# A change to a kernel

A Trainium2 kernel in raw Bass. Each change is traced through the code before it is run; then its result is given, and at the end why.

## The inputs

The reference program's inputs, by name, type and shape:

~~~text
x: float32 [4, 512, 256]
ctx_1024: float32 [4, 1024, 256]
mask_1x1xSxS2_ik0: int32 [1, 1, 512, 1024]
L0_attn_w_qkv: float32 [256, 3072]
L0_attn_w_o: float32 [1024, 256]
L0_attn_log_p: float32 [16, 1, 1]
L0_attn_log_a: float32 [16, 1, 1]
L0_attn_w1: float32 [32, 32]
L0_attn_b1: float32 [32]
L0_attn_w2: float32 [32, 16]
L0_attn_b2: float32 [16]
L0_xattn_Wq: float32 [256, 256]
L0_xattn_Wk: float32 [256, 256]
L0_xattn_Wv: float32 [256, 256]
L0_xattn_Wo: float32 [256, 256]
L0_xattn_bo: float32 [256]
L0_ffn_Wq: float32 [256, 512]
L0_ffn_Wk: float32 [256, 512]
L0_ffn_Ws: float32 [256, 40]
L0_ffn_Wd: float32 [256, 40]
L0_ffn_Wv: float32 [5, 256, 64]
L0_ffn_Wo: float32 [5, 64, 256]
L1_attn_W_qkv: float32 [768, 256]
L1_attn_W_o: float32 [256, 256]
L1_xattn_w_q: float32 [256, 256]
L1_xattn_b_q: float32 [256]
L1_xattn_w_k: float32 [256, 256]
L1_xattn_b_k: float32 [256]
L1_xattn_w_v: float32 [256, 256]
L1_xattn_b_v: float32 [256]
L1_xattn_w_o: float32 [256, 256]
L1_xattn_b_o: float32 [256]
L1_ffn_gate_w: float32 [32, 256]
L1_ffn_gate_bias: float32 [32]
L1_ffn_w_gate: float32 [32, 128, 256]
L1_ffn_w_up: float32 [32, 128, 256]
L1_ffn_w_down: float32 [32, 256, 128]
L1_ffn_sh_gate: float32 [256, 256]
L1_ffn_sh_up: float32 [256, 256]
L1_ffn_sh_down: float32 [256, 256]
~~~

## The kernel

This version passes the check below. Parts that the changes do not touch are left out, as marked.

~~~python
import itertools
import numpy as np
import concourse.bass as bass
from concourse import mybir
from contextlib import ExitStack
F32 = mybir.dt.float32
BF16 = mybir.dt.bfloat16
I32 = mybir.dt.int32
U32 = mybir.dt.uint32
ALU = mybir.AluOpType
ACT = mybir.ActivationFunctionType
AX = mybir.AxisListType
P = 128
B, S, DM = 4, 512, 256
NI = S // P
KD = DM // P
CTX = 1024
# ... lines 18 to 40 left out
    def link(self, ins):
        self.n += 1
        ins.then_inc(self.sem, 1)
        self.eng.wait_ge(self.sem, self.n)
# ... lines 45 to 50 left out
class Steps:
# ... lines 52 to 60 left out
    def end_round(self, sems=()):
        if self.clears:
            clear_all(self.eng, sems)
        self.end()
        while self.k % NBARS:
            self.end()
class Attn16:
# ... lines 68 to 78 left out
        self.step = 2 if rope else 1
# ... lines 80 to 108 left out
        return sum(len(self.pairs_at(x)) for x in range(t))
    def slot_order(self):
        ns, lead = self.ns, 4
        rate = 2 * ns // self.half
        tiles = [("s", h, e) for h in range(NH) for e in range(ns)]
        order, ends, at = list(tiles[:2 * ns + lead]), [], 2 * ns + lead
# ... lines 115 to 126 left out
    def rows_after(self, t):
        def ready(t):
            return sum(self.tile_slot[h, self.ns - 1] < self.slots_to[t] for h in range(NH)) if t >= 0 else 0
        return range(ready(t - 1) if t > 0 else 0, ready(t))
NH = 16
HD = 16
NE, NSH = 32, 2
WARM_LN, WARM_T, WARM_STACK = 22, 6, 3
WARM_ROUND, WARM_CLEAR = 12, 8
WARM_HEAD, WARM_ROW = 4, 3
WARM_BLOCKS = 40
TOPK = 8
# ... lines 139 to 147 stand in the diff
CE = Attn16("E", CTX, False, True, False, True)
CFG = {"B": CB, "D": CD, "E": CE}
QPART = [0, 0, 0, 1, 1, 2]
KPART = [0, 1, 2, 0, 1, 0]
# ... lines 152 to 154 left out
GROUP_AT = {8 * t + first: 3 * t + gr for t in range(2) for gr, (first, _) in enumerate(HEAD_GROUPS)}
# ... lines 156 to 158 left out
def y_tile(ps, stage, i):
    if stage == "C":
        return ps[:, 2 + i, 0:Y_COLS]
    return ps[:, 7 - i // 2, (i % 2) * Y_COLS:(i % 2 + 1) * Y_COLS]
EARLY = {"A": [3, 2, 1], "B": [0, 1], "C": [0, 1, 2], "D": [0, 1], "E": [0, 1]}
def decoder(nc, io, out, rounds=B):
    ctx = ExitStack()
    with ctx:
        def sb(name, shape, dt=F32):
            return ctx.enter_context(nc.sbuf_tensor(name, shape, dt))
# ... lines 169 to 172 left out
        counting = []
        x = sb("x", [P, NI, DM])
        xn = sb("xn", [P, NI, ROW])
        xnT = sb("xnT", [P, KD, S])
        ctxT = sb("ctxT", [P, KD, CTX])
# ... lines 178 to 183 left out
        mnegT = sb("mnegT", [P, CTX // P, S], BF16)
        live = sb("live", [P, S])
# ... lines 186 to 191 left out
        cosD = sb("cosD", [P, S])
        sinD = sb("sinD", [P, S])
        boB = sb("boB", [P, DM])
        bvE = sb("bvE", [P, DM])
        boE = sb("boE", [P, DM])
        ones = sb("ones_row", [1, P])
# ... lines 198 to 204 stand in the diff
        before_last = sb("before_last", [P, NE])
        slot8 = sb("slot8", [P, NI, TOPK], U32)
        table = sb("table", [P, 2, 2], I32)
# ... lines 208 to 217 left out
        cosA = sb("cosA", [P, S])
        sinA = sb("sinA", [P, S])
        WCOLS = 3712
        wbuf = sb("wbuf", [P, 2, WCOLS])
        ps = ctx.enter_context(nc.psum_tensor("ps", [P, 8, BANK], F32))
        bars = [ctx.enter_context(nc.semaphore(f"phase{k}")) for k in range(NBARS)]
        setup_loaded = ctx.enter_context(nc.semaphore("setup_loaded"))
        setup_dve = ctx.enter_context(nc.semaphore("setup_dve"))
        setup_pool_sem = ctx.enter_context(nc.semaphore("setup_pool"))
        setup_pe_sem = ctx.enter_context(nc.semaphore("setup_pe"))
        setup_act = ctx.enter_context(nc.semaphore("setup_act"))
        ctx_loaded = sem("ctx_loaded")
        x_stored = ctx.enter_context(nc.semaphore("x_stored"))
# ... lines 231 to 246 left out
        sm = {}
        for c in CFG:
            if c in STAGES:
                for n in ("proj", "cast", "val", "split", "v_mm", "v_up", "v_zero", "k_ones", *(f"stack_in{gr}" for gr in GROUP_AT.values()), "slot_mm", "slot_free",
                          "m_parts", "m_mm", "m_row", "st_mm", "exp", "pv", "o_up", "recip", "y_mm"):
                    sm[c, n] = sm["B", n] if c == "D" and "B" in STAGES else sem(f"{n}_{c}")
# ... lines 253 to 280 left out
        def W(stage, first, cols):
            return wbuf[:, slot_of[stage], first:first + cols]
        def ln_stats(ch, rows, var, early=()):
# ... lines 284 to 290 left out
        def ln_scaled(dve, ch, rows, powered, n, done, to=xn):
# ... lines 292 to 295 left out
            for i in range(NI):
                nc.vector.tensor_scalar(to[:, i, 0:DM], rows(i), mv[:, i, 0:1], rstd[:, i:i + 1],
                                        ALU.subtract, ALU.mult).then_inc(done, 1)
        def add_residual(stage, i, start):
            nc.tensor.matmul(y_tile(ps, stage, i), ident[:, :], x[:, i, :], start=start, stop=False, skip_group_check=(stage != "C"))
        def ln_dve(dve, ch, n, before):
# ... lines 302 to 305 left out
            rows = lambda i: y_tile(ps, before, i)
# ... lines 307 to 318 left out
        def next_pool(pool):
            pool.wait_ge(next_var, 1)
            nc.gpsimd.tensor_tensor(rstd[:, :], mv[:, :, 1], half[:, :], ALU.pow).then_inc(next_pow, 1)
# ... lines 322 to 343 left out
        def a16_sp(sp, c):
            m = M16
            g = lambda n: sm[c.name, n]
            sp.dma_start(m["KS"][KR:KST, :, :].rearrange("p h n -> p (h n)").bitcast(mybir.dt.uint16), io["k_unit"].partition_broadcast(3)).then_inc(g("k_ones"), 16)
            for kind, t, gr in c.moves:
                n = S if kind == "q" else c.nk
                stack, parts, order = (m["QS"], m["QP"], QPART) if kind == "q" else (m["KS"], m["KP"], KPART)
# ... lines 351 to 353 left out
                for r, a in enumerate(order):
                    sp.dma_start(stack[HD * r:HD * (r + 1), 8 * t + first:8 * t + first + width, 0:n],
                                 parts[HD * first:HD * (first + width), a, t, 0:n]).then_inc(g(f"stack_in{3 * t + gr}"), 16)
        def a16_pool(pool, ch, c):
            vp = M16["VP"][:, 0:c.nj, :, :].rearrange("p j h d -> p (j h) d")
            ch.link(nc.gpsimd.memset(vp[:, :, HD:32], 0.0))
            nc.gpsimd.memset(vp[:, :, HD:HD + 1], 1.0).then_inc(sm[c.name, "v_zero"], 1)
        def a16_pe(pe, c, n):
# ... lines 362 to 371 left out
            def project(e):
                kind, t, f = c.tiles[e]
# ... lines 374 to 417 left out
            pe.wait_ge(g("val"), len(c.tiles))
# ... lines 419 to 540 left out
            for i in range(NI):
                nc.tensor.matmul(y_tile(ps, c.name, i), m["ON"][3][:, i * P:(i + 1) * P],
                                 W(c.name, wo + 3 * DM, DM), start=False, stop=True, skip_group_check=True).then_inc(g("y_mm"), 1)
        def a16_act(act, c, n):
            m = M16
            g = lambda s: sm[c.name, s]
            def val(e):
                kind, t, f = c.tiles[e]
# ... lines 549 to 558 left out
                if c.masked:
                    nc.scalar.activation(o, ps[:, c.bank(e), :], ACT.Identity, bias=(bqE if kind == "q" else bkE)[:, t:t + 1]).then_inc(g("val"), 1)
# ... lines 561 to 609 left out
        def a16_dve(dve, ch, c):
            m = M16
            g = lambda s: sm[c.name, s]
            def parts(dst, src, rest, last_sem, cast=False):
# ... lines 614 to 617 left out
                nc.vector.tensor_tensor(dst(2), rest, dst(1), ALU.subtract).then_inc(last_sem, 1)
            for k, e in enumerate(c.split_order):
                kind, t, f = c.tiles[e]
# ... lines 621 to 655 left out
            for k, slot in enumerate(c.slots):
# ... lines 657 to 661 left out
                elif slot[0] == "den":
# ... lines 663 to 666 left out
                    nc.vector.tensor_copy(m["rqs"][:, :, :, :], spread(m["rq"][:, :, :], 3, [P, NI, 4, 32])).then_inc(g("recip"), 1)
# ... lines 668 to 673 left out
                if c.name in x_biased and k == c.tile_slot[NH - 1, c.ns - 1]:
                    bo = boB if c.name == "B" else boE
                    nc.vector.tensor_tensor(x[:, :, :], x[:, :, :], spread(bo[:, :], 1, [P, NI, DM]), ALU.add).then_inc(x_biased[c.name], 1)
# ... lines 677 to 681 left out
        EXTRA = {}
        SETUP_MORE = {}
        def named(prefix, *names):
            if prefix in STAGES:
                for n in names:
                    sm[prefix, n] = sem(f"{n}_{prefix}")
        def spread(ap, axis, shape):
            return ap.unsqueeze(axis).broadcast_to(shape)
# ... lines 690 to 749 left out
        def c_pe(pe, _, n, st):
            m = MC
            g = lambda s: sm["C", s]
            pe.wait_ge(w_loaded["C"], 16)
# ... lines 754 to 770 left out
                    last = nc.tensor.matmul(ps[:, 5 + x % 3, :], W("C", base + 512 * k, P), xnT[:, k, :],
                                            start=(k == 0), stop=(k == KD - 1))
# ... lines 773 to 806 left out
            def back(q):
# ... lines 808 to 890 left out
        def mix(ch, part, i, done):
# ... lines 892 to 902 left out
            nc.vector.tensor_tensor(m["V"][:, i, h0 * CW:(h0 + nh) * CW], half[:, 0, :], by[:, 4, :], ALU.add).then_inc(sm["C", "v_up"], 1)
            ch.eng.wait_ge(sm["C", "v_up"], done)
# ... lines 905 to 913 left out
                    ch.link(nc.gpsimd.tensor_tensor(t, m["at"][:, q % 2, :, :].rearrange("p i (h k) -> p i h k", h=2), pick, ALU.mult))
# ... lines 915 to 920 left out
        def c_dve(dve, ch, n, st):
# ... lines 922 to 952 left out
                return nc.vector.tensor_tensor(m["at"][:, q % 2, i, :].rearrange("p (h k) -> p h k", h=2),
                                               ps[:, 6 + q % 2, i * P:(i + 1) * P].rearrange("p (h k) -> p h k", h=2),
                                               spread(m["rden"][:, i, 2 * q:2 * q + 2], 2, [P, 2, CW]), ALU.mult)
# ... lines 956 to 1002 left out
            for i in EARLY["C"]:
                dve.wait_ge(g("y_mm"), i + 1)
                last = nc.vector.bn_stats(out=st6[:, i, :], in_=y_tile(ps, "C", i))
            ch.link(last)
            dve.wait_ge(g("y_mm"), NI)
# ... lines 1008 to 1016 stand in the diff
            m["sc"] = sb2("f_sc", [P, NI, NE])
            m["sb"] = sb2("f_sb", [P, NI, NE])
            m["mb"] = sb2("f_mb", [P, NI, NE])
            m["rp"] = sb2("f_rp", [P, NI, NE])
# ... lines 1021 to 1023 left out
            m["c1"] = sb2("f_c1", [P, NI * 128])
            m["c2"] = sb2("f_c2", [P, NI * 128])
            m["gs"] = sb2("f_gs", [P, NI, 8])
            m["gm"] = sb2("f_gm", [P, NI, 8])
# ... lines 1028 to 1033 stand in the diff
            return m
        MF = scope(f_mem)
        ahead = sem("ahead")
        ahead_x = sem("ahead_x")
        def load_next_x(sp, b, signal):
            sp.dma_start(M1["x"][:, :, :], io["x"][bass.ds(b, 1), :, :].rearrange("o (t p) d -> p (o t) d", p=P)).then_inc(signal, 16)
        def load_ahead(sp, b, x_signal, signal):
            load_next_x(sp, b, x_signal)
            sp.dma_start(M1["w"][:, :, :], io["wA"].rearrange("(k p) c -> p k c", p=P)).then_inc(signal, 16)
            sp.dma_start(M1["wo"][:, :, :], io["woA"].rearrange("(k p) c -> p k c", p=P)).then_inc(signal, 16)
        def f_sp(sp, b, last):
            for e in range(NSH):
                sp.dma_start(MF["w"][:, e, :], io["wF"][e]).then_inc(w_in[e], 16)
# ... lines 1047 to 1053 left out
        def f_pe(pe, _, n, st):
# ... lines 1055 to 1075 left out
            def ranks():
                pe.wait_ge(g("chosen"), 1)
# ... lines 1078 to 1092 left out
        def f_act(act, _, n, st):
            m = MF
            g = lambda s: sm["F", s]
# ... lines 1096 to 1102 left out
        def f_dve(dve, ch, n, st):
            m = MF
            g = lambda s: sm["F", s]
            f2 = lambda t: m[t][:, :, :]
# ... lines 1107 to 1114 stand in the diff
            ch.link(nc.vector.tensor_tensor(f2("sb"), f2("sc"), spread(gateB[:, :], 1, [P, NI, NE]), ALU.add))
            by4 = m["sb"][:, :, :].rearrange("p i (g e) -> p (i g) e", e=4)
            c = lambda t, k: m[t][:, 0:NI * 8 * k * k if k == 4 else NI * 64].rearrange("p (a e f) -> p a e f", e=k, f=k)
            top_mask(ch, by4, NI * 8, 4, 2, c("c1", 4), c("c2", 4), m["m4"][:, :, :])
# ... lines 1119 to 1123 left out
            ch.link(nc.vector.tensor_tensor(m["mb"][:, :, :].rearrange("p i (g e) -> p (i g) e", e=4), by4,
                                            spread(m["gm"][:, :, :].rearrange("p i g -> p (i g)"), 2, [P, NI * 8, 4]), ALU.mult))
# ... lines 1126 to 1128 left out
            for i in range(NI):
                last = nc.vector.match_replace(m["rp"][:, i, :], m["t8"][:, i, :], m["mb"][:, i, :], -1e30)
            ch.link(last)
            ch.link(nc.vector.tensor_tensor(f2("rp"), f2("rp"), f2("mb"), ALU.is_lt))
            nc.vector.tensor_copy(m["cb"][:, :, :], f2("rp")).then_inc(g("chosen"), 1)
# ... lines 1134 to 1136 left out
            ch.link(nc.vector.tensor_reduce(m["sum"][:, :], f2("mb"), AX.X, ALU.add))
            ch.link(nc.vector.tensor_scalar(m["sum"][:, :], m["sum"][:, :], 1e-20, None, ALU.add))
            ch.link(nc.vector.reciprocal(m["sum"][:, :], m["sum"][:, :]))
            ch.link(nc.vector.tensor_tensor(f2("mb"), f2("mb"), spread(m["sum"][:, :], 2, [P, NI, NE]), ALU.mult))
            ch.link(nc.vector.tensor_scalar(weight, f2("mb"), 2.5, None, ALU.mult))
            ln_scaled(dve, ch, lambda i: M1["x"][:, i, :], next_pow, 0, next_xn, m["xnA"])
            dve.wait_ge(g("down"), NSH)
            for h in range(2):
                rows = x[:, 2 * h:2 * h + 2, :]
                nc.vector.tensor_tensor(rows, rows, ps[:, 6 + h, :].rearrange("p (i c) -> p i c", i=2), ALU.add)
            dve.wait_ge(g("rank_mm"), 1)
            ch.link(nc.vector.tensor_tensor(key, ps[:, 4, 0:NI * NE].rearrange("p (i e) -> p i e", i=NI), spread(taken[:, :], 1, [P, NI, NE]), ALU.add))
            ch.link(nc.vector.tensor_copy(before_last[:, :], taken[:, :]))
            ch.link(nc.vector.tensor_tensor(taken[:, :], taken[:, :], ps[:, 4, NI * NE:(NI + 1) * NE], ALU.add))
            nc.vector.tensor_scalar(ends[:, :], taken[:, :], -1.0, None, ALU.add)
            ch.link(nc.vector.tensor_tensor(key, key, f2("rp"), ALU.mult))
            for i in range(NI):
# ... lines 1154 to 1166 stand in the diff
        LATE = (0, 1, 2, 3, 4, 19, 20)
        def g_mem(sb2):
            m = {}
            m["xb"] = sb2("g_xb", [P, RX - XSLOTS, ROW])
            m["xT"] = sb2("g_xT", [P, RT, KD, P])
            m["si"] = sb2("g_si", [P, 2, P])
            m["h"] = sb2("g_h", [P, RH, P])
            m["hT"] = sb2("g_hT", [P, 2, P])
# ... lines 1175 to 1202 stand in the diff
        def g_sp(sp):
            g = lambda s: sm["G", s]
            m = MG
# ... lines 1206 to 1211 stand in the diff
                if b == NFULL:
# ... lines 1213 to 1239 stand in the diff
            def turn_x(b):
                pe.wait_ge(g(f"x_in{b % RX}"), 16 * (b // RX + 1))
                if b >= 2:
                    pe.wait_ge(g("xt_up"), b - 1)
                for k in range(KD):
                    last = nc.tensor.transpose(ps[:, b % 2, k * P:(k + 1) * P], x_block(b)[:, k * P:(k + 1) * P], ident[:, :])
                last.then_inc(g("xt_mm"), 1)
            def up(b, e):
# ... lines 1248 to 1250 left out
                for k in range(KD):
                    last = nc.tensor.matmul(ps[:, 2 + b % 2, 0:2 * P], m["xT"][:, b % RT, k, :],
                                            m["W"][:, bass.ds(e, 1), 2 * P * k:2 * P * (k + 1)].rearrange("p o c -> p (o c)"),
                                            start=(k == 0), stop=(k == KD - 1))
                last.then_inc(g("gu_mm"), 1)
            def turn_h(b):
# ... lines 1257 to 1259 left out
                nc.tensor.transpose(ps[:, 4 + b % 2, 0:P], m["h"][:, b % RH, :], ident[:, :]).then_inc(g("ht_mm"), 1)
            def down(b, e):
                pe.wait_ge(g("ht_up"), b + 1)
                if b >= 2:
                    pe.wait_ge(g("y_up"), b - 1)
# ... lines 1265 to 1269 left out
            pe.wait_ge(experts_in, 16 * (NE - len(LATE)))
            pe.wait_ge(g("late_in"), 16 * len(LATE))
            pe.wait_ge(g("tables"), 1)
# ... lines 1273 to 1285 left out
        def g_act(act):
            g = lambda s: sm["G", s]
            m = MG
            for b in range(-AHEAD_T, NBLOCK):
                t, u = b + AHEAD_T, b + AHEAD_U
                if t < NBLOCK:
                    act.wait_ge(g("xt_mm"), t + 1)
                    if t >= RT:
                        act.wait_ge(g("gu_mm"), t - RT + 1)
                    nc.scalar.activation(m["xT"][:, t % RT, :, :], ps[:, t % 2, 0:DM].rearrange("p (k c) -> p k c", k=KD), ACT.Copy).then_inc(g("xt_up"), 1)
# ... lines 1296 to 1305 left out
        def g_dve(dve):
            g = lambda s: sm["G", s]
            m = MG
# ... lines 1309 to 1311 left out
            size, start, onward = (w[:, 2 * NE * k:2 * NE * (k + 1)] for k in (1, 2, 3))
# ... lines 1313 to 1315 left out
            part, at, second = (w[:, 28 * NE + 2 * k:28 * NE + 2 * k + 2] for k in range(3))
            steps16 = spread(moeC[:, NE:NE + 16], 1, [P, NE, 16])
            number = moeC[:, NE + 16:NE + 18]
            nc.vector.tensor_tensor(had, before_last[:, :], moeC[:, 0:NE], ALU.subtract)
            ch.link(nc.vector.tensor_tensor(has, taken[:, :], moeC[:, 0:NE], ALU.subtract))
            ch.link(nc.vector.tensor_scalar(had, had, P - 0.5, None, ALU.subtract))
            ch.link(nc.vector.tensor_tensor(full, spread(had, 2, [P, NE, 16]), steps16, ALU.is_gt))
# ... lines 1323 to 1330 stand in the diff
            ch.link(nc.vector.tensor_tensor(onward, onward, size, ALU.subtract))
            before = size
            for n, step in enumerate((1, 2, 4, 8, 16, 32)):
                into = run[n % 2]
                nc.vector.tensor_copy(into[:, 0:step], before[:, 0:step])
                ch.link(nc.vector.tensor_tensor(into[:, step:2 * NE], before[:, step:2 * NE], before[:, 0:2 * NE - step], ALU.add))
                before = into
            ch.link(nc.vector.tensor_tensor(past, spread(before, 1, [P, 2, 2 * NE]), spread(number, 2, [P, 2, 2 * NE]), ALU.is_le))
            ch.link(nc.vector.tensor_reduce(part, past, AX.X, ALU.add))
            ch.link(nc.vector.tensor_tensor(past, past, spread(onward, 1, [P, 2, 2 * NE]), ALU.mult))
            ch.link(nc.vector.tensor_reduce(at, past, AX.X, ALU.add))
            nc.vector.tensor_scalar(second, part, NE - 0.5, -1.0 * NE, ALU.is_gt, ALU.mult)
# ... lines 1343 to 1349 stand in the diff
                if u < NBLOCK:
                    dve.wait_ge(g("silu"), u + 1)
                    if u >= RH:
                        dve.wait_ge(g("ht_mm"), u - RH + 1)
                    nc.vector.tensor_tensor(m["h"][:, u % RH, :], m["si"][:, u % 2, :], ps[:, 2 + u % 2, P:2 * P], ALU.mult).then_inc(g("hid"), 1)
# ... lines 1355 to 1370 stand in the diff
        SA_R = [4, 2, 1, 1]
        CH_R = [8, 4, 4, 4]
        CHUNKS = [(i, r) for i in A_TI for r in range(0, AQ, CH_R[i])]
# ... lines 1374 to 1378 left out
        sk = [nc.dram_tensor(f"scores{i}", (AU * AH, AQ * (i + 1) * P), F32, kind="Internal").ap() for i in range(NI)]
# ... lines 1380 to 1424 left out
        VALUES_AT = [[0, 0], [0, 0, 1, 1], [0, 0, 1, 1, 2, 2, 3, 3], [0, 1, 2, 3, 4, 4, 5, 5]]
        def turn_banks():
            after = [[] for _ in range(NU + 4)]
            for c in range(NCHUNK):
# ... lines 1429 to 1433 left out
                if TILE_END[i] == c:
                    at = [units[-1] + 1 + d for d in VALUES_AT[i]]
# ... lines 1436 to 1448 left out
        def load_ctx(sp, b):
            sp.dma_start(ctxT[:, :, :], io["ctxT"][bass.ds(b, 1), :, :].rearrange("o (k p) j -> p (o k) j", p=P)).then_inc(ctx_loaded, 16)
        def a_sp(sp, b, n, st):
            g = lambda s: sm["A", s]
            def store(hq, k):
                i = A_TI[k]
                L = (i + 1) * P
                sp.wait_ge(g("s_up"), NI * hq + k + 1)
                rows = sk[i].rearrange("(u h) (q j) -> h q u j", u=AU, q=AQ)
                for hh in range(4):
                    sp.dma_start(rows[4 * hq + hh], M2["Ss"][i][:, hh * L:(hh + 1) * L]).then_inc(g(f"out{i}"), 16)
            def stored(i):
# ... lines 1461 to 1489 left out
        def a_pe(pe, _, n, st):
# ... lines 1491 to 1493 left out
            def project(e):
# ... lines 1495 to 1497 left out
                kind, hf = divmod(r, 2)
# ... lines 1499 to 1526 left out
            def up(k):
                c, q0 = A_UNITS[k]
                i, r, _, L = chunk(c)
                R = SA_R[i]
# ... lines 1531 to 1534 left out
                def scored(e, b):
                    rows = slice(32 * e, 32 * e + 32)
# ... lines 1537 to 1539 left out
                def distant(e, b, q):
                    rows = slice(32 * e, 32 * e + 32)
# ... lines 1542 to 1544 left out
                tiles = list(itertools.product(range(4), range(2)))
# ... lines 1546 to 1566 left out
            def down(k):
# ... lines 1568 to 1573 left out
                for e in range(4):
                    for b in range(2):
                        rows = slice(64 * b, 64 * b + 64)
# ... lines 1577 to 1579 left out
            def turn(y, c, k):
                _, _, _, L = chunk(c)
# ... lines 1582 to 1637 left out
        def a_act(act, _, n, st):
            g = lambda s: sm["A", s]
            m = M2
            for hq in range(NI):
                for k in range(NI):
                    i = A_TI[k]
                    L = (i + 1) * P
# ... lines 1645 to 1653 left out
            def weights(c):
                _, _, R, L = chunk(c)
# ... lines 1656 to 1674 left out
        def a_dve(dve, ch, n, st):
# ... lines 1676 to 1691 left out
            dve.wait_ge(x_stored, 16)
            ch.link(nc.vector.tensor_copy(x[:, :, :], m["x"]))
            def refined(k):
# ... lines 1695 to 1698 left out
                for b in range(2):
                    first = q0 + b * R
                    rows = fin(c)[:, first * L:(first + R) * L]
                    nc.vector.tensor_tensor(rows, rows, ps[:, A_DOWN + b, 0:R * L], ALU.add).then_inc(g("mixed"), 1)
# ... lines 1703 to 1712 left out
            def normal(c):
                _, _, R, L = chunk(c)
# ... lines 1715 to 1757 left out
        def more_sp(sp):
            sp.dma_start(gateW[:, :, :], io["gateW"].rearrange("(k p) e -> p k e", p=P)).then_inc(setup_loaded, 16)
            sp.dma_start(gateB[:, :], io["gateB"].partition_broadcast(P)).then_inc(x_stored, 16)
            sp.dma_start(w1A[:, :, :], io["w1A"].rearrange("p (a c) -> p a c", a=2)).then_inc(setup_loaded, 16)
            for t, n in ((w2A, "w2A"), (b1A, "b1A"), (cosA, "cosA"), (sinA, "sinA"), (MK["lp"][:, 0:1], "lp"),
                         (MK["lp"][:, 1:2], "la"), (MK["b2"][:, 0:1], "b2"), (MK["dist"], "dist"), (MK["ahead"], "ahead"),
                         (moeC, "moeC"), (MK["tri"], "tri")):
                sp.dma_start(t if len(n) == 2 else t[:, :], io[n]).then_inc(setup_loaded, 16)
        def more_dve(dve):
            m = MK
            n = [0]
            def link(ins):
                n[0] += 1
                ins.then_inc(kt_dve, 1)
                dve.wait_ge(kt_dve, n[0])
# ... lines 1773 to 1778 left out
            dve.wait_ge(kt_act, 3)
            nc.vector.tensor_scalar(m["kt"][:, :], m["kt"][:, :], m["e"][:, 0:1], None, ALU.mult).then_inc(kt_ready, 1)
            dve.wait_ge(kt_ready, 1)
# ... lines 1782 to 1789 stand in the diff
            m = MK
            act.wait_ge(kt_dve, 2)
            nc.scalar.activation(m["la"][:, :], m["e"][:, :], ACT.Exp).then_inc(kt_act, 1)
# ... lines 1793 to 1801 left out
        SETUP_MORE.update(sp=more_sp, pool=more_pool, dve=more_dve, act=more_act)
        def setup_mem(sb2):
            return dict(mi=sb2("mi", [P, NI, CTX], I32), mt=sb2("mt", [P, CTX // P, S], I32), dg=sb2("dg", [P, S]),
                        ones=sb2("ones", [P, P]), cf=sb2("cf", [P, 2, P]), mm=sb2("mm", [P, NI]))
        SU = scope(setup_mem)
        def setup_sp(sp):
            sp.dma_start(SU["mi"][:, :, :], io["mask"].rearrange("(i p) j -> p i j", p=P)).then_inc(setup_loaded, 16)
            sp.dma_start(SU["mt"][:, :, :], io["maskT"].rearrange("(j p) i -> p j i", p=P)).then_inc(setup_loaded, 16)
            for t, n in ((cosD, "cosD"), (sinD, "sinD"), (bqE, "bqE"), (bkE, "bkE")):
                sp.dma_start(t[:, :], io[n]).then_inc(setup_loaded, 16)
            for t, n in ((boB, "boB"), (bvE, "bvE"), (boE, "boE")):
                sp.dma_start(t[:, :], io[n].partition_broadcast(P)).then_inc(setup_loaded, 16)
# ... lines 1814 to 1829 left out
        def setup_vector(dve):
# ... lines 1831 to 1838 left out
            dve.wait_ge(setup_loaded, N_SETUP * 16)
            nc.vector.tensor_scalar(mneg[:, :, :], SU["mi"][:, :, :], 0.0, MASKED, ALU.is_equal, ALU.mult).then_inc(setup_dve, 1)
            nc.vector.tensor_scalar(mnegT[:, :, :], SU["mt"][:, :, :], 0.0, MASKED, ALU.is_equal, ALU.mult).then_inc(setup_dve, 1)
            dve.wait_ge(setup_dve, 2)
            nc.vector.tensor_reduce(SU["mm"][:, :], mneg[:, :, :], AX.X, ALU.max).then_inc(setup_dve, 1)
            dve.wait_ge(setup_dve, 3)
            nc.vector.tensor_scalar(livec[:, :], SU["mm"][:, :], -1.0, None, ALU.is_ge).then_inc(setup_dve, 1)
            dve.wait_ge(setup_dve, 4)
            for i in range(NI):
                nc.vector.tensor_scalar(SU["dg"][:, i * P:(i + 1) * P], ident[:, :], livec[:, i:i + 1], None, ALU.mult).then_inc(setup_dve, 1)
                nc.vector.tensor_scalar(mneg[:, i, :], mneg[:, i, :], livec[:, i:i + 1], None, ALU.mult)
            dve.wait_ge(setup_act, 1)
# ... lines 1851 to 1853 left out
        def setup_pe(pe):
            pe.wait_ge(setup_dve, 4 + NI)
            nc.tensor.matmul(ps[:, 0, :], SU["ones"][:, :], SU["dg"][:, :], start=True, stop=True).then_inc(setup_pe_sem, 1)
        def setup_scalar(act):
            act.wait_ge(setup_pe_sem, 1)
            nc.scalar.activation(live[:, :], ps[:, 0, :], ACT.Copy).then_inc(setup_act, 1)
# ... lines 1860 to 1862 left out
        def load_weights(sp, s):
            sp.dma_start(W(s, 0, WIDTH[s]), io["w" + s]).then_inc(w_loaded[s], 16)
        @block.sync
        def _(sp):
            st = Steps(sp, bars, True)
            setup_sp(sp)
            load_ahead(sp, 0, first_loaded, first_loaded)
            sp.wait_ge(first_loaded, 3 * 16)
# ... lines 1871 to 1877 stand in the diff
                for n, s in enumerate(STAGES):
                    if s in CFG:
                        a16_sp(sp, CFG[s])
                    elif s == "F":
                        f_sp(sp, b, last)
                    else:
# ... lines 1884 to 1891 stand in the diff
                        clear_all(sp, done_by_now)
                    st.end()
                    if s == "A":
                        sp.sem_clear(x_stored)
                    if s == "B":
                        clear_all(sp, [sem_b for (stage, _), sem_b in sm.items() if stage == "B"])
                st.end_round([s for s in counting if s not in done_by_now])
                sp.dma_start(x_rows(b), x[:, :, :]).then_inc(x_stored, 16)
# ... lines 1900 to 1995 left out
def lay_out_more(d, a, ktiles):
# ... lines 1997 to 2019 left out
    halves = np.arange(1024).reshape(4, 4, 2, 32).transpose(0, 2, 1, 3).reshape(-1)
    d["wA"] = a["L0_attn_w_qkv"][:, np.concatenate([halves, 1024 + halves, np.arange(2048, 3072)])]
    d["woA"] = a["L0_attn_w_o"]
    w1, w2 = np.zeros((2, 4, 2, 16, 2, 32), np.float32), np.zeros((2, 2, 32, 2, 16), np.float32)
# ... lines 2024 to 2027 left out
    d["k_minus"] = np.full(16 * 1024, 0xBF80, np.uint16)
    d["w1A"], d["w2A"] = w1.reshape(2, P, 64).transpose(1, 0, 2).reshape(P, P), w2.reshape(P, 32)
    d["b1A"] = np.tile(a["L0_attn_b1"], 4).reshape(P, 1)
# ... lines 2031 to 2045 stand in the diff
    d["ahead"] = np.where(off < 0, np.float32(NEG), np.float32(0))
def lay_out(i):
    import numpy as np
    def ktiles(w):
        k = w.shape[0] // P
        return w.reshape(k, P, w.shape[1]).transpose(1, 0, 2).reshape(P, -1)
    def padded_out(w):
        q = np.zeros((NH, 32, w.shape[1]), w.dtype)
# ... lines 2054 to 2056 left out
    swap = np.arange(DM) ^ 1
    d = {}
    d["x"] = np.concatenate([a["x"], a["x"][:1]])
    d["ctxT"] = a["ctx_1024"].transpose(0, 2, 1)
# ... lines 2061 to 2074 left out
def kernel(**inputs):
# ... lines 2076 to 2079 left out
    arrays, io = {}, {}
    for name, a in lay_out(inputs).items():
        arrays[f"in_{name}"] = a
        io[name] = nc.dram_tensor(f"in_{name}", a.shape, _mybir.dt.from_np(a.dtype), kind="ExternalInput").ap()
# ... lines 2084 to 2087 left out
~~~

## The check

Each version is built for the chip and then run in the instruction-level simulator with its race detector on. The run must end, and the outputs must be finite and agree with the reference within bounds. A version can fail by a data race, a semaphore race, a deadlock, NaN or inf, wrong values, a read of memory that it has not written, or a refusal by the build. The simulator fills memory that was never written with NaN and refuses most reads of bytes that still belong to an earlier tile.

## Change 1, to the kernel above

~~~diff
--- before.py
+++ after.py
@@ -139,9 +139,9 @@
 TOKENS = B * S
 ROOM = TOKENS + P
 NBLOCK = (TOKENS * TOPK + NE * (P - 1)) // P
+NSPARE = NBLOCK - TOKENS * TOPK // P
 NFULL = -(-((TOKENS - S) * TOPK - NE * (P - 1)) // P)
-ROW = DM + 1 + NE + 1
-NACC = 4
+ROW = DM + 2 * NE
 GROWN = S + P
 CB = Attn16("B", CTX, False, False, False, True)
 CD = Attn16("D", S, True, False, True, False)
@@ -198,7 +198,8 @@
         bqE = sb("bqE", [P, 2])
         bkE = sb("bkE", [P, 2])
         tri = sb("tri", [P, 8, 8])
-        moeC = sb("moeC", [P, 3 * NE + 18 + NI])
+        moeC = sb("moeC", [P, 3 * NE + 18 + 2 * NI])
+        first_part = sb("first_part", [P, NI])
         earlierb = sb("earlierb", [P, P], BF16)
         onesb = sb("onesb", [P, P], BF16)
         taken = sb("taken", [P, NE])
@@ -1008,9 +1009,10 @@
         EXTRA["C"] = dict(pe=c_pe, act=c_act, dve=c_dve, pool=c_pool, sp=lambda *a: None)
         named("F", "lg_mm", "lg_exp", "chosen", "rank_mm", "slots", "gu_mm", "silu", "gu", "down")
         w_in = [sem(f"w_in{e}_F") for e in range(NSH)]
-        slot_rows = nc.dram_tensor("slot_rows", (NE * ROOM + P, ROW), F32, kind="Internal").ap()
-        sums = [nc.dram_tensor(f"sums{r}", (ROOM, DM), F32, kind="Internal").ap() for r in range(NACC)]
-        padded, zeroed, experts_in = setup_loaded, setup_act, setup_dve
+        slot_rows = nc.dram_tensor("slot_rows", (NE * ROOM + NSPARE * P, ROW), F32, kind="Internal").ap()
+        parts = nc.dram_tensor("parts", (TOKENS * TOPK + (NE + NSPARE) * P, DM), F32, kind="Internal").ap()
+        x_kept_rows = nc.dram_tensor("x_kept_rows", (TOKENS, DM), F32, kind="Internal").ap()
+        padded, experts_in = setup_loaded, setup_dve
         def f_mem(sb2):
             m = {}
             m["w"] = sb2("f_w", [P, NSH, 3 * DM])
@@ -1028,6 +1030,7 @@
             m["sum"] = sb2("f_sum", [P, NI])
             m["cb"] = sb2("f_cb", [P, NI, NE], BF16)
             m["key"] = sb2("f_key", [P, NI, NE])
+            m["upto"] = sb2("f_upto", [P, 2, NI, NE // 2 + NE])
             m["si"] = sb2("f_si", [P, 2, S])
             m["gu"] = sb2("f_gu", [P, 2, S])
             m["xnA"] = sb2("f_xnA", [P, NI, DM])
@@ -1107,8 +1110,7 @@
             def product(e):
                 dve.wait_ge(g("silu"), e + 1)
                 nc.vector.tensor_tensor(m["gu"][:, e, :], m["si"][:, e, :], ps[:, 2 + e, :], ALU.mult).then_inc(g("gu"), 1)
-            key, weight = f2("key"), xn[:, :, DM + 1:DM + 1 + NE]
-            nc.vector.tensor_scalar(xn[:, :, DM], xn[:, :, DM], S * 1.0, None, ALU.add)
+            key, weight = f2("key"), xn[:, :, DM:DM + NE]
             dve.wait_ge(g("lg_exp"), 1)
             ch.link(nc.vector.tensor_scalar(f2("sc"), f2("sc"), 1.0, None, ALU.add))
             ch.link(nc.vector.reciprocal(f2("sc"), f2("sc")))
@@ -1154,13 +1156,28 @@
                 last = nc.vector.max(m["p8"][:, i, :], m["key"][:, i, :])
             ch.link(last)
             ch.link(nc.vector.tensor_scalar(slot8[:, :, :], m["p8"][:, :, :], -1.0, None, ALU.add))
-        EXTRA["F"] = dict(pe=f_pe, act=f_act, dve=f_dve, pool=lambda pool, *_: next_pool(pool), sp=f_sp)
+        def f_pool(pool, ch, n, st):
+            m = MF
+            to = [m["upto"][:, r, :, :] for r in range(2)]
+            half_e = NE // 2
+            nc.gpsimd.memset(m["upto"][:, :, :, 0:half_e], 0.0)
+            ch.link(nc.gpsimd.tensor_tensor(first_part[:, :], first_part[:, :], moeC[:, NE + 18 + NI:NE + 18 + 2 * NI], ALU.add))
+            next_pool(pool)
+            pool.wait_ge(sm["F", "chosen"], 1)
+            now, step = m["rp"][:, :, :], 1
+            ch.link(nc.gpsimd.tensor_copy(to[0][:, :, half_e:], m["rp"][:, :, :]))
+            for r, step in enumerate((1, 2, 4, 8, 16)):
+                a, b = to[r % 2], to[(r + 1) % 2]
+                ch.link(nc.gpsimd.tensor_tensor(b[:, :, half_e:], a[:, :, half_e:], a[:, :, half_e - step:half_e + NE - step], ALU.add))
+            ch.link(nc.gpsimd.tensor_tensor(b[:, :, half_e:], b[:, :, half_e:], m["rp"][:, :, :], ALU.subtract))
+            nc.gpsimd.tensor_tensor(xn[:, :, DM + NE:DM + 2 * NE], b[:, :, half_e:], spread(first_part[:, :], 2, [P, NI, NE]), ALU.add)
+        EXTRA["F"] = dict(pe=f_pe, act=f_act, dve=f_dve, pool=f_pool, sp=f_sp)
         def to_slots(pool):
             for i in range(NI):
                 for k in range(TOPK):
                     nc.gpsimd.indirect_dma_start(out=slot_rows, out_offset=bass.IndirectOffsetOnAxis(ap=slot8[:, i, k:k + 1], axis=0),
                                                  in_=xn[:, i, :], in_offset=None).then_inc(scattered, 16)
-        RX, RT, RH, RY = 9, 3, 3, 24
+        RX, RT, RH, RY, RB = 9, 3, 3, 8, 3
         NT = B * NI
         AHEAD_T, AHEAD_U = 3, 2
         XSLOTS = NI * DM // ROW
@@ -1175,28 +1192,25 @@
             m["W"] = sb2("g_W", [P, NE, 3 * DM])
             return m
         MG = scope(g_mem)
-        MG["sum"] = MG["W"][:, :, :].rearrange("p e c -> p (e c)")[:, 0:NACC * NT * DM].rearrange("p (r t c) -> p r t c", r=NACC, t=NT)
+        MG["back"] = MG["W"][:, :, :].rearrange("p e c -> p (e c)").rearrange("p (r t c) -> p r t c", r=RB, t=NI)
         MG["y"] = wbuf[:, :, :].rearrange("p a c -> p (a c)")[:, 0:RY * DM].rearrange("p (r c) -> p r c", r=RY)
-        token = ctxT[:, 0, 0:RY].bitcast(U32)
+        MG["kept"] = wbuf[:, :, :].rearrange("p a c -> p (a c)")[:, RY * DM:(RY + NT) * DM].rearrange("p (t c) -> p t c", t=NT)
+        part_row = ctxT[:, 0, 0:RY].bitcast(U32)
         scratch = ctxT[:, 1, :]
         x_flat = x[:, :, :].rearrange("p i d -> p (i d)")
         moe_signals = ("tables", "late_in", *(f"x_in{r}" for r in range(RX)), "xt_mm", "xt_up", "gu_mm", "silu", "hid", "ht_mm", "ht_up", "y_mm", "y_up",
-                       *(f"added{r}" for r in range(NACC)), *(f"sums_in{q}" for q in range(B)), "summed", "stored")
+                       *(f"part_out{r}" for r in range(RY)), "kept_in", *(f"parts_in{q}" for q in range(B)), "summed", "stored")
         sm.update({("G", signal): s for signal, s in zip(moe_signals, [s for (stage, _), s in list(sm.items()) if stage in "CE"])})
         def x_block(b):
             r = b % RX
             return x_flat[:, r * ROW:(r + 1) * ROW] if r < XSLOTS else MG["xb"][:, r - XSLOTS, :]
         def x_rows(b):
-            return sums[0][0:TOKENS, :].rearrange("(b t p) d -> p b t d", p=P, t=NI)[:, bass.ds(b, 1), :, :].rearrange("p o t d -> p (o t) d")
+            return x_kept_rows.rearrange("(b t p) d -> p b t d", p=P, t=NI)[:, bass.ds(b, 1), :, :].rearrange("p o t d -> p (o t) d")
         def load_experts(sp, group):
             for e in group:
                 sp.dma_start(MG["W"][:, e, :], io["wF"][NSH + e]).then_inc(sm["G", "late_in"] if e in LATE else experts_in, 16)
-        def zero_sums(sp):
-            sp.dma_start(sums[0][TOKENS:ROOM, :], io["nil"][TOKENS:ROOM, :]).then_inc(zeroed, 16)
-            for r in range(1, NACC):
-                sp.dma_start(sums[r], io["nil"]).then_inc(zeroed, 16)
         def pad_experts(sp):
-            sp.dma_start(slot_rows[NE * ROOM:NE * ROOM + P, :], io["padrows"][0:P, :]).then_inc(padded, 16)
+            sp.dma_start(slot_rows[NE * ROOM:NE * ROOM + NSPARE * P, :], io["padtail"]).then_inc(padded, 16)
             for e in range(NE):
                 end = sp.value_load(ends[0:1, e:e + 1], min_val=ROOM * e, max_val=ROOM * e + TOKENS - S)
                 sp.dma_start(slot_rows[bass.ds(end, GROWN), :], io["padrows"]).then_inc(padded, 16)
@@ -1206,6 +1220,7 @@
             load_experts(sp, LATE)
             sp.wait_ge(padded, 16 * (NE + 1))
             sp.wait_ge(x_stored, 16)
+            sp.dma_start(m["kept"], x_kept_rows.rearrange("(t p) d -> p t d", p=P)).then_inc(g("kept_in"), 16)
             sp.wait_ge(g("tables"), 1)
             by_block = slot_rows.rearrange("(a p) d -> a p d", p=P)
             for b in range(NBLOCK):
@@ -1213,27 +1228,28 @@
                     sp.wait_ge(scattered, 16 * B * NI * TOPK)
                 if b >= RX:
                     sp.wait_ge(g("y_up"), b - RX + 1)
-                at = sp.value_load(table[b % P:b % P + 1, 1, b // P:b // P + 1], min_val=0, max_val=NE * ROOM // P)
+                at = sp.value_load(table[b % P:b % P + 1, 1, b // P:b // P + 1], min_val=0, max_val=NE * ROOM // P + NSPARE - 1)
                 sp.dma_start(x_block(b), by_block[bass.ds(at, 1), :, :].rearrange("o p d -> p (o d)")).then_inc(g(f"x_in{b % RX}"), 16)
-            for r in range(NACC):
-                sp.wait_ge(g(f"added{r}"), 16 * len(range(r, NBLOCK, NACC)))
+            for r in range(RY):
+                sp.wait_ge(g(f"part_out{r}"), 16 * len(range(r, NBLOCK, RY)))
+            def parts_back(q):
+                if q >= RB:
+                    sp.wait_ge(g("summed"), q - RB + 1)
+                sp.dma_start(m["back"][:, q % RB, :, :], parts[S * TOPK * q:S * TOPK * (q + 1), :].rearrange("(t p k) d -> p t (k d)", p=P, k=TOPK)).then_inc(g(f"parts_in{q}"), 16)
+            for q in range(RB):
+                parts_back(q)
             for q in range(B):
-                for r in range(NACC):
-                    sp.dma_start(m["sum"][:, r, NI * q:NI * (q + 1), :], sums[r][S * q:S * (q + 1), :].rearrange("(t p) d -> p t d", p=P)).then_inc(g(f"sums_in{q}"), 16)
-            for q in range(B):
+                if q + RB < B:
+                    parts_back(q + RB)
                 sp.wait_ge(g("summed"), q + 1)
-                sp.dma_start(out[q].rearrange("(t p) d -> p t d", p=P), m["sum"][:, 0, NI * q:NI * (q + 1), :]).then_inc(g("stored"), 16)
+                sp.dma_start(out[q].rearrange("(t p) d -> p t d", p=P), m["kept"][:, NI * q:NI * (q + 1), :]).then_inc(g("stored"), 16)
             sp.wait_ge(g("stored"), 16 * B)
         def g_pool(pool):
             g = lambda s: sm["G", s]
-            pool.wait_ge(x_stored, 16)
-            pool.wait_ge(zeroed, 16 * NACC)
             for b in range(NBLOCK):
                 pool.wait_ge(g("y_up"), b + 1)
-                if b >= NACC:
-                    pool.wait_ge(g(f"added{b % NACC}"), 16 * (b // NACC))
-                nc.gpsimd.indirect_dma_start(out=sums[b % NACC], out_offset=bass.IndirectOffsetOnAxis(ap=token[:, b % RY:b % RY + 1], axis=0),
-                                             in_=MG["y"][:, b % RY, :], in_offset=None, compute_op=ALU.add).then_inc(g(f"added{b % NACC}"), 16)
+                nc.gpsimd.indirect_dma_start(out=parts, out_offset=bass.IndirectOffsetOnAxis(ap=part_row[:, b % RY:b % RY + 1], axis=0),
+                                             in_=MG["y"][:, b % RY, :], in_offset=None).then_inc(g(f"part_out{b % RY}"), 16)
         def g_pe(pe):
             g = lambda s: sm["G", s]
             m = MG
@@ -1323,8 +1339,8 @@
             ch.link(nc.vector.tensor_reduce(size[:, 0:NE], full, AX.X, ALU.add))
             ch.link(nc.vector.tensor_tensor(full, spread(has, 2, [P, NE, 16]), steps16, ALU.is_gt))
             ch.link(nc.vector.tensor_reduce(size[:, NE:2 * NE], full, AX.X, ALU.add))
-            nc.vector.tensor_copy(start[:, 0:NE], moeC[:, NE + 18 + NI:2 * NE + 18 + NI])
-            nc.vector.tensor_tensor(start[:, NE:2 * NE], moeC[:, NE + 18 + NI:2 * NE + 18 + NI], size[:, 0:NE], ALU.add)
+            nc.vector.tensor_copy(start[:, 0:NE], moeC[:, NE + 18 + 2 * NI:2 * NE + 18 + 2 * NI])
+            nc.vector.tensor_tensor(start[:, NE:2 * NE], moeC[:, NE + 18 + 2 * NI:2 * NE + 18 + 2 * NI], size[:, 0:NE], ALU.add)
             ch.link(nc.vector.tensor_tensor(size[:, NE:2 * NE], size[:, NE:2 * NE], size[:, 0:NE], ALU.subtract))
             ch.link(nc.vector.tensor_scalar(onward[:, 2 * NE - 1:2 * NE], start[:, 2 * NE - 1:2 * NE], -1.0, NE * ROOM / P, ALU.mult, ALU.add))
             ch.link(nc.vector.tensor_tensor(onward[:, 0:2 * NE - 1], start[:, 1:2 * NE], start[:, 0:2 * NE - 1], ALU.subtract))
@@ -1343,7 +1359,7 @@
             ch.link(nc.vector.tensor_tensor(at, at, number, ALU.add))
             ch.link(nc.vector.tensor_tensor(part, part, second, ALU.add))
             nc.vector.tensor_scalar(table[:, 0, :], part, NE - 1.0, None, ALU.min)
-            nc.vector.tensor_scalar(table[:, 1, :], at, NE * ROOM / P, None, ALU.min).then_inc(g("tables"), 1)
+            nc.vector.tensor_scalar(table[:, 1, :], at, NE * ROOM / P + NSPARE - 1, None, ALU.min).then_inc(g("tables"), 1)
             dve.wait_ge(g("tables"), 1)
             for b in range(-AHEAD_U, NBLOCK):
                 u = b + AHEAD_U
@@ -1355,16 +1371,23 @@
                 if b >= 0:
                     e = dve.value_load(table[b % P:b % P + 1, 0, b // P:b // P + 1], min_val=0, max_val=NE - 1)
                     if b >= RY:
-                        dve.wait_ge(g(f"added{b % NACC}"), 16 * (b // NACC - RY // NACC + 1))
+                        dve.wait_ge(g(f"part_out{b % RY}"), 16 * (b // RY))
                     dve.wait_ge(g("y_mm"), b + 1)
-                    nc.vector.tensor_copy(token[:, b % RY:b % RY + 1], x_block(b)[:, DM:DM + 1])
-                    nc.vector.tensor_scalar(m["y"][:, b % RY, :], ps[:, 6 + b % 2, 0:DM], x_block(b)[:, bass.ds(e + (DM + 1), 1)], None, ALU.mult).then_inc(g("y_up"), 1)
+                    nc.vector.tensor_copy(part_row[:, b % RY:b % RY + 1], x_block(b)[:, bass.ds(e + (DM + NE), 1)])
+                    nc.vector.tensor_scalar(m["y"][:, b % RY, :], ps[:, 6 + b % 2, 0:DM], x_block(b)[:, bass.ds(e + DM, 1)], None, ALU.mult).then_inc(g("y_up"), 1)
+            dve.wait_ge(g("kept_in"), 16)
             for q in range(B):
-                tiles = slice(NI * q, NI * (q + 1))
-                dve.wait_ge(g(f"sums_in{q}"), 16 * NACC)
-                nc.vector.tensor_tensor(m["sum"][:, 2, tiles, :], m["sum"][:, 2, tiles, :], m["sum"][:, 3, tiles, :], ALU.add)
-                ch.link(nc.vector.tensor_tensor(m["sum"][:, 0, tiles, :], m["sum"][:, 0, tiles, :], m["sum"][:, 1, tiles, :], ALU.add))
-                nc.vector.tensor_tensor(m["sum"][:, 0, tiles, :], m["sum"][:, 0, tiles, :], m["sum"][:, 2, tiles, :], ALU.add).then_inc(g("summed"), 1)
+                rows = m["kept"][:, NI * q:NI * (q + 1), :]
+                back = m["back"][:, q % RB, :, :].rearrange("p t (k c) -> p k t c", k=TOPK)
+                dve.wait_ge(g(f"parts_in{q}"), 16)
+                for k in range(TOPK // 2):
+                    last = nc.vector.tensor_tensor(back[:, k, :, :], back[:, k, :, :], back[:, k + 4, :, :], ALU.add)
+                ch.link(last)
+                for k in range(2):
+                    last = nc.vector.tensor_tensor(back[:, k, :, :], back[:, k, :, :], back[:, k + 2, :, :], ALU.add)
+                ch.link(last)
+                ch.link(nc.vector.tensor_tensor(back[:, 0, :, :], back[:, 0, :, :], back[:, 1, :, :], ALU.add))
+                nc.vector.tensor_tensor(rows, rows, back[:, 0, :, :], ALU.add).then_inc(g("summed"), 1)
         AH, AW = 16, 64
         AQ, AU = 16, 8
         A_TI = list(range(NI))[::-1]
@@ -1782,8 +1805,7 @@
             nc.vector.scalar_tensor_tensor(out=biasA[:, :], in0=m["kt"][:, :], scalar=m["b2"][:, 0:1], in1=m["ahead"][:, :],
                                            op0=ALU.add, op1=ALU.add)
             nc.vector.memset(onesb[:, :], 1.0)
-            nc.vector.memset(xn[:, :, DM + 1:ROW], 0.0)
-            nc.vector.tensor_copy(xn[:, :, DM], moeC[:, NE + 18:NE + 18 + NI])
+            nc.vector.tensor_copy(first_part[:, :], moeC[:, NE + 18:NE + 18 + NI])
             nc.vector.tensor_copy(earlierb[:, :], m["tri"][:, :])
             nc.vector.tensor_copy(taken[:, :], moeC[:, 0:NE])
         def more_act(act):
@@ -1871,7 +1893,7 @@
             for _ in range(SETUP_PHASES):
                 st.end()
             st.end()
-            st.end_round(counting + [padded, zeroed, experts_in])
+            st.end_round(counting + [padded, experts_in])
             done_by_now = [ctx_loaded, *x_biased.values(), *w_loaded.values(), *(a for (stage, _), a in sm.items() if stage != STAGES[-1])]
             def one_round(b, last):
                 load_weights(sp, ORDER[0])
@@ -1884,8 +1906,6 @@
                         EXTRA[s]["sp"](sp, b, n, st)
                     if s in ORDER and ORDER.index(s) + 1 < len(ORDER):
                         load_weights(sp, ORDER[ORDER.index(s) + 1])
-                    if last and s == "C":
-                        zero_sums(sp)
                     if last and s == "E":
                         pad_experts(sp)
                     if s == STAGES[-1]:
@@ -2031,15 +2051,17 @@
     d["lp"], d["la"], d["b2"] = (np.tile(a["L0_attn_" + n].reshape(-1), 8).reshape(P, 1) for n in ("log_p", "log_a", "b2"))
     d["cosA"], d["sinA"] = rope_half_tables()
     part = np.arange(P)[:, None]
-    d["moeC"] = np.zeros((P, 3 * NE + 18 + NI), np.float32)
+    d["moeC"] = np.zeros((P, 3 * NE + 18 + 2 * NI), np.float32)
     d["moeC"][:, 0:NE] = np.arange(NE) * ROOM + 1
     d["moeC"][:, NE:NE + 16] = np.arange(16) * P
     d["moeC"][:, NE + 16:NE + 18] = part + P * np.arange(2)
-    d["moeC"][:, NE + 18:NE + 18 + NI] = part + P * np.arange(NI) - S
-    d["moeC"][:, NE + 18 + NI:] = np.tile(np.arange(NE) * (ROOM // P), 2)
+    d["moeC"][:, NE + 18:NE + 18 + NI] = (part + P * np.arange(NI) - S) * TOPK
+    d["moeC"][:, NE + 18 + NI:NE + 18 + 2 * NI] = S * TOPK
+    d["moeC"][:, NE + 18 + 2 * NI:] = np.tile(np.arange(NE) * (ROOM // P), 2)
     d["padrows"] = np.zeros((GROWN, ROW), np.float32)
-    d["padrows"][:, DM] = TOKENS + np.arange(GROWN) % P
-    d["nil"] = np.zeros((ROOM, DM), np.float32)
+    d["padrows"][:, DM + NE:] = TOKENS * TOPK + np.arange(NE) * P + np.arange(GROWN)[:, None] % P
+    d["padtail"] = np.zeros((NSPARE * P, ROW), np.float32)
+    d["padtail"][:, DM + NE:] = TOKENS * TOPK + NE * P + np.arange(NSPARE * P)[:, None]
     d["tri"] = (part < np.arange(P)).astype(np.float32)
     off = 504 + part // 16 - np.arange(632)[None, :]
     d["dist"] = np.abs(off).astype(np.float32)
~~~

### Trace

1. The diff, hunk by hunk.
 - Constants: NSPARE is added, ROW becomes DM + 2·NE, NACC goes.
 - `moeC` widens by NI; `first_part` [P, NI] is new.
 - DRAM: `slot_rows` grows; `parts` and `x_kept_rows` replace `sums`; `zeroed` goes.
 - `f_mem` gains `upto`. `f_dve` moves the weights to xn columns DM to DM+NE.
 - `f_pool` is new: a prefix sum on Pool, ending in xn columns DM+NE to DM+2·NE.
 - G: RY is 8 and RB is 3; views `back`, `kept`, `part_row`; signals `part_out0..7` and `kept_in`; `zero_sums` goes; the spare tail uses `padtail`.
 - `g_sp`, `g_pool`, `g_dve`: scatter to `parts`, reload in three slots, sum eight terms.
 - `more_dve`, the clear list and `lay_out_more` follow.

2. Sizes. NBLOCK = (16384 + 4064)//128 = 159, so NSPARE = 159 − 128 = 31. ROOM = 2176, so NE·ROOM/P = 544. `slot_rows` has 544 + 31 = 575 blocks, and the clamp 544 + 30 = 574 is the last one. A block n past the total gets at = n − total + 544. The total is at least 128, so block 158 gives 574 at most. In bounds.

3. Do two padding rows share a destination in `parts`? A pad of expert e has 16384 + 128e + (row mod 128). One expert pads fewer than 128 consecutive rows in its last block, so the residues differ. The tail has 16384 + 4096 + 0..3967, each once. The last is 24447, and `parts` has 16384 + 63·128 = 24448 rows. Distinct and in bounds.

4. Are the token destinations right? `first_part` starts at (p + 128i − 512)·8 and gains 4096 per round; round 0 gives (p + 128i)·8 and round 3 adds 12288. The prefix uses 16 zero columns and steps 1, 2, 4, 8, 16; step 16 reads columns 0 to 31. The trips write to[1], to[0], to[1], to[0], to[1], so `b` is to[1]. Subtracting `rp` makes the sum exclusive, giving ranks 0 to 7. Every row below 16384 is written once when eight experts are chosen.

5. Is `rp` stable for Pool? DVE links the `is_lt`, then the copy to `cb` raises `chosen`; the printed later uses of `rp` read it. The opening memset has no increment, but two later links on the same engine are waited before the pad columns are read. Pool touches no PSUM here. Closed.

6. G views. `wbuf` has 7424 columns; y takes 2048 and kept 4096, ending at 6144. W has 24576 columns; `back` is 3·4·2048 = 24576 exactly. Does a reload overwrite W under a matmul? SP first waits every `part_out`, which follows `y_up`, which follows `y_mm`. Closed.

7. Slot reuse for y and `part_row`. Slot 0 at b = 8 waits `part_out0` ≥ 16, at b = 16 waits 32, and b = 152 waits 304. Each scatter waits `y_up`, and the DVE wait stands before both writes of the slot. Two DMAs never share one `part_out` in flight. SP's last count is 16·20 for r = 0 to 6 and 16·19 for r = 7, matching 159 blocks.

8. Final sums. SP loads q = 0, 1, 2; at q = 0 it waits `summed` ≥ 1, then loads q = 3 into slot 0. DVE's steps 4, 2, 1 are each linked before use. `kept_in` is waited before rows are read. No cycle.

9. Signals. The list has 2 + 9 + 9 + 8 + 1 + 4 + 2 = 35 names, zipped onto the C and E semaphores. E supplies 25 if HEAD_GROUPS has three groups; C must give ten, and its name list is left out. Undecided on the page, though C is a large stage.

10. Removed lines. The `x_stored` wait of `g_pool` guarded `sums[0]`, which is gone; `kept` is loaded by SP after its own `x_stored` wait. The zero memset of the weight columns goes, and `weight` writes all 32 columns before each scatter. The part columns are rewritten each round in F.

11. Who orders the part columns before the scatter reads them? The writer is the last line of `f_pool`: `nc.gpsimd.tensor_tensor(xn[:, :, DM + NE:DM + 2 * NE], b[:, :, half_e:], ...)`. It has neither `then_inc` nor `ch.link`, unlike the lines of the chain before it. The reader is `to_slots`, with `in_=xn[:, i, :]`, all 320 columns, moved by DMA engines.

12. Does the queue order it? Both are issued on Pool, but the Trainium skill's GPSIMD page says an instruction's completion gates only what waits on its semaphore, and consecutive Pool instructions are no barrier. A DMA reading the bytes needs that completion. Earlier links cover only earlier instructions.

13. Can another engine's signal cover it? In the old code every F write of xn was on DVE, followed there by the linked `slot8`, so completion was waited before the phase ended. The Pool write has no such successor: `next_pool` and its `next_pow` stand before the prefix. `st.end()` may close the gap if it drains Pool; the body of `Steps.end` is left out. A plain sequencer increment would not, since the Trainium skill's PSUM page warns that a trailing nop's increment is no completion signal.

14. Weighing. Indices, spaces, counts and slot waits close. The riskiest access is the scatter's read of xn columns 288 to 319 after an unsignalled Pool write; no printed line orders it. A stale read would also send rows to wrong places, but the detector would meet the unordered access first. The forecast is a data race on xn, held with reserve because the phase end is not printed.

Verdict before the run: it fails with a data race (chance of passing: 45 in 100).

### Result

The version passed the check. It also gave the right result on a Trainium2 chip.

## Why change 1 passed

A near version failed with a data race:

~~~text
RaceCondition: Single-core race (core 0)
WRITE(parts) without proper synchronization with prior op WRITE(parts) that updates o_up_E to 176, but this WRITE only waited on o_up_E >= 160 since its last clear or decrement (32 increments before that are not counted). Both are SDMA packets (numbered per (queue, engine) ring, over the whole run, in the order their producers registered them): prior is packet #210 on SWDGE queue 0 (qPoolDynamic) engine 8; current is packet #213 on SWDGE queue 0 (qPoolDynamic) engine 14: different SDMA engines of one queue, and nothing but a waited semaphore orders packets across engines. Remedy: wait the earl [cut]
[cut]
~~~

From that version to this one:

~~~diff
--- before.py
+++ after.py
@@ -140,4 +140,5 @@
 ROOM = TOKENS + P
 NBLOCK = (TOKENS * TOPK + NE * (P - 1)) // P
+NSPARE = NBLOCK - TOKENS * TOPK // P
 NFULL = -(-((TOKENS - S) * TOPK - NE * (P - 1)) // P)
 ROW = DM + 2 * NE
@@ -1009,6 +1010,6 @@
         named("F", "lg_mm", "lg_exp", "chosen", "rank_mm", "slots", "gu_mm", "silu", "gu", "down")
         w_in = [sem(f"w_in{e}_F") for e in range(NSH)]
-        slot_rows = nc.dram_tensor("slot_rows", (NE * ROOM + P, ROW), F32, kind="Internal").ap()
-        parts = nc.dram_tensor("parts", (TOKENS * TOPK + P, DM), F32, kind="Internal").ap()
+        slot_rows = nc.dram_tensor("slot_rows", (NE * ROOM + NSPARE * P, ROW), F32, kind="Internal").ap()
+        parts = nc.dram_tensor("parts", (TOKENS * TOPK + (NE + NSPARE) * P, DM), F32, kind="Internal").ap()
         x_kept_rows = nc.dram_tensor("x_kept_rows", (TOKENS, DM), F32, kind="Internal").ap()
         padded, experts_in = setup_loaded, setup_dve
@@ -1210,5 +1211,5 @@
                 sp.dma_start(MG["W"][:, e, :], io["wF"][NSH + e]).then_inc(sm["G", "late_in"] if e in LATE else experts_in, 16)
         def pad_experts(sp):
-            sp.dma_start(slot_rows[NE * ROOM:NE * ROOM + P, :], io["padrows"][0:P, :]).then_inc(padded, 16)
+            sp.dma_start(slot_rows[NE * ROOM:NE * ROOM + NSPARE * P, :], io["padtail"]).then_inc(padded, 16)
             for e in range(NE):
                 end = sp.value_load(ends[0:1, e:e + 1], min_val=ROOM * e, max_val=ROOM * e + TOKENS - S)
@@ -1228,5 +1229,5 @@
                 if b >= RX:
                     sp.wait_ge(g("y_up"), b - RX + 1)
-                at = sp.value_load(table[b % P:b % P + 1, 1, b // P:b // P + 1], min_val=0, max_val=NE * ROOM // P)
+                at = sp.value_load(table[b % P:b % P + 1, 1, b // P:b // P + 1], min_val=0, max_val=NE * ROOM // P + NSPARE - 1)
                 sp.dma_start(x_block(b), by_block[bass.ds(at, 1), :, :].rearrange("o p d -> p (o d)")).then_inc(g(f"x_in{b % RX}"), 16)
             for r in range(RY):
@@ -1359,5 +1360,5 @@
             ch.link(nc.vector.tensor_tensor(part, part, second, ALU.add))
             nc.vector.tensor_scalar(table[:, 0, :], part, NE - 1.0, None, ALU.min)
-            nc.vector.tensor_scalar(table[:, 1, :], at, NE * ROOM / P, None, ALU.min).then_inc(g("tables"), 1)
+            nc.vector.tensor_scalar(table[:, 1, :], at, NE * ROOM / P + NSPARE - 1, None, ALU.min).then_inc(g("tables"), 1)
             dve.wait_ge(g("tables"), 1)
             for b in range(-AHEAD_U, NBLOCK):
@@ -2059,5 +2060,7 @@
     d["moeC"][:, NE + 18 + 2 * NI:] = np.tile(np.arange(NE) * (ROOM // P), 2)
     d["padrows"] = np.zeros((GROWN, ROW), np.float32)
-    d["padrows"][:, DM + NE:] = TOKENS * TOPK + np.arange(GROWN)[:, None] % P
+    d["padrows"][:, DM + NE:] = TOKENS * TOPK + np.arange(NE) * P + np.arange(GROWN)[:, None] % P
+    d["padtail"] = np.zeros((NSPARE * P, ROW), np.float32)
+    d["padtail"][:, DM + NE:] = TOKENS * TOPK + NE * P + np.arange(NSPARE * P)[:, None]
     d["tri"] = (part < np.arange(P)).astype(np.float32)
     off = 504 + part // 16 - np.arange(632)[None, :]
~~~

The easiest place to break is the scatter in `g_pool`. Up to eight blocks can be in flight, and `part_out{b % RY}` orders only block b against block b + 8. So nothing orders neighbouring blocks' writes to `parts`, and no row may be written by two of them.

Token rows come from `first_part` plus the exclusive prefix sum, so they are distinct. Padding rows were not distinct in the near version: `TOKENS * TOPK + np.arange(GROWN)[:, None] % P` sent every expert's padding to the same 128 rows, and all spare blocks were clamped to one block.

In creation order, with three head groups (`HEAD_GROUPS` is not printed), `o_up_E` falls on `part_out2`, so its count of 176 is that of block 82. That lies below the minimum of 128 real blocks, so the reported pair is likely two experts' part-filled blocks. The message names no rows.

The line that holds is `np.arange(NE) * P + np.arange(GROWN)[:, None] % P`: a block of expert e reads column `e + (DM + NE)`, so each expert has its own 128 rows. For spare blocks, `padtail`, the larger `slot_rows` and the raised clamp do the same. A spare-block collision alone was not run.

The rule that only a waited semaphore orders packets across engines comes from the message; the Trainium skill's DMA page agrees.

The trace in hindsight. The facts of steps 11 and 12 stand: the last write of `f_pool` carries no increment, and the queue alone does not order it against `in_=xn[:, i, :]`. Step 13 left the phase end open, since the body of `Steps.end` is not printed. Step 14 went wrong: it forecast a race on `xn` from the lack of a printed ordering line.

Printed lines pointed the other way. `to_slots` shows no wait of its own even for `slot8`, which DVE writes, so that hand-over already rests on something outside the function. At the end of `more_dve`, `nc.vector.tensor_copy(first_part[:, :], ...)` and the copies to `earlierb` and `taken` also carry no increment, yet `f_pool` reads `first_part` on another engine with no wait beside it. Bare last writes before a phase end are therefore a habit of this kernel. The run reported no race on `xn`.

Step 3 had the decisive fact, distinct rows across experts and spare blocks, but did not say that step 7's semaphores leave different slots unordered, which is why it mattered. Step 14 then named the wrong riskiest access. The counts in steps 2, 3, 6, 7 and 9 stand.

To carry over. When one accumulating chain becomes plain scatters on several slot semaphores, check that no row, padding included, is the target of two blocks in flight. Before calling an unsignalled last write a race, see how other printed hand-overs at a phase end are ordered.
